# A change to a kernel

A Trainium2 kernel in raw Bass. Each change is traced through the code before it is run; then its result is given, and at the end why.

## The inputs

From the reference program:

~~~python
kernel_name = 'mk_gps_d2_gnn_r16_a80ff8'
~~~

The reference program's inputs, by name, type and shape:

~~~text
x: float32 [6250, 256]
src: int32 [100000]
dst: int32 [100000]
edge_weight: float32 [100000]
L0_gnn_w1: float32 [256, 256]
L0_gnn_gamma1: float32 [256]
L0_gnn_beta1: float32 [256]
L0_gnn_w2: float32 [256, 256]
L0_gnn_eps_weight: float32 [1]
L0_gnn_gamma_h: float32 [256]
L0_gnn_beta_h: float32 [256]
L0_mix_wq: float32 [256, 256]
L0_mix_bq: float32 [256]
L0_mix_wk: float32 [256, 256]
L0_mix_bk: float32 [256]
L0_mix_wv: float32 [256, 256]
L0_mix_bv: float32 [256]
L0_mix_wo: float32 [256, 256]
L0_mix_bo: float32 [256]
L0_ffn_router_w: float32 [32, 256]
L0_ffn_router_b: float32 [32]
L0_ffn_W1: float32 [32, 256, 64]
L0_ffn_b1: float32 [32, 64]
L0_ffn_W2: float32 [32, 64, 256]
L0_ffn_b2: float32 [32, 256]
L1_gnn_W1: float32 [256, 256]
L1_gnn_b1: float32 [256]
L1_gnn_W2: float32 [256, 256]
L1_gnn_b2: float32 [256]
L1_mix_W_qk: float32 [2, 256, 256]
L1_mix_b_qk: float32 [2, 256]
L1_mix_W_v: float32 [256, 256]
L1_mix_b_v: float32 [256]
L1_mix_gamma: float32 [256]
L1_mix_beta: float32 [256]
L1_ffn_W_fx: float32 [256, 512]
L1_ffn_b_fx: float32 [512]
L1_ffn_W_x: float32 [256, 512]
L1_ffn_b_x: float32 [512]
L1_ffn_W_slice: float32 [64, 64]
L1_ffn_b_slice: float32 [64]
L1_ffn_W_q: float32 [64, 64]
L1_ffn_W_k: float32 [64, 64]
L1_ffn_W_v: float32 [64, 64]
L1_ffn_W_out: float32 [512, 256]
L1_ffn_b_out: float32 [256]
L1_ffn_temperature: float32 [1, 8, 1, 1]
~~~

## The kernel

This version passes the check below. Parts that the changes do not touch are left out, as marked.

~~~python
from contextlib import ExitStack
import concourse.bass as bass
from concourse import mybir
F32 = mybir.dt.float32
I32 = mybir.dt.int32
BF16 = mybir.dt.bfloat16
ALU = mybir.AluOpType
ACT = mybir.ActivationFunctionType
AX = mybir.AxisListType
N, E, D = 6250, 100000, 256
P = 128
C = D // P
BODY = 2 * P
FULL = N // BODY
LAST = N - FULL * BODY
NTILE = 2 * FULL + 1
# ... lines 17 to 21 left out
WIN = 128
NW = (FULL + 1) * BODY
COLS = 512
NBLK = -(-N // COLS)
FAR = 65536.0
HEADS, EXPERTS, HID = 8, 32, 64
SLICES, SDIM = 64, 64
# ... lines 29 to 31 left out
def wait(eng, sem, value, gate=None):
    if isinstance(value, int):
        if value > 0:
            eng.wait_ge(sem, value)
        return
    eng.wait_ge(sem, value)
    if gate is not None:
        eng.sem_inc(gate, 1)
# ... lines 40 to 43 left out
def rows(ap, i, tiles, width=None):
# ... lines 45 to 62 left out
                def _(pool):
                    for s in self.sems:
                        pool.sem_clear(s)
        self.ctx.close()
    def sem(self, name):
        if name in POOL_DMA:
            return self.pool_dma(name)
        s = self.ctx.enter_context(self.nc.semaphore(name + self.tag))
        self.sems.append(s)
        return s
# ... lines 73 to 88 left out
        self.first, self.last = n == 0, n == FULL
        self.tiles = (LAST,) if self.last else (P, P)
        self.w, self.k, self.wt = self.tiles[0], len(self.tiles), sum(self.tiles)
def pipeline(eng, *steps):
    for p in range(FULL + 1 + max(lag for _, lag in steps)):
        for step, lag in steps:
            if 0 <= p - lag <= FULL:
                step(Unit(p - lag))
def free(eng, sem, u, step=1, gate=None):
    wait(eng, sem, (u.n - (SLOTS - 1)) * step, gate)
class Slots:
    def __init__(self, st, name, shape, dt=F32, dma=None):
# ... lines 101 to 105 left out
    def part(self, u):
        return self.buf[u.j][0:u.w, 0:u.k, :]
    def load(self, eng, u, src):
        eng.dma_start(self.part(u), rows(src, u.n, u.tiles)).then_inc(self.sem[u.j], 16)
    def store(self, eng, u, dst, width=None):
        eng.dma_start(rows(dst, u.n, u.tiles), self.part(u) if width is None else self.buf[u.j][0:u.w, 0:u.k, 0:width]).then_inc(self.sem[u.j], 16)
    def landed(self, eng, u, gate=None, of=1):
        wait(eng, self.sem[u.j], 16 * of * (u.r + 1), gate)
    def sent(self, eng, u, gate=None):
# ... lines 115 to 118 left out
class PipedNorm:
    def __init__(self, st, tag, src, width=D, dma="pool", xn=None):
# ... lines 121 to 128 left out
        self.gate = st.sem("norm_gate" + tag)
# ... lines 130 to 140 left out
    def root(self, pool, u, gate):
        wait(pool, self.ve_done, u.n + 1, gate)
        free(pool, self.xn_done, u, gate=gate)
# ... lines 144 to 172 left out
                def load(dst, src):
                    sp.dma_start(dst, src, allow_slow_non_contiguous=True).then_inc(wld, 16)
                    nload[0] += 1
# ... lines 176 to 314 left out
def stage_front(nc, kit, a, d):
    k = kit
    with Stage(nc, kit) as st:
# ... lines 318 to 323 left out
        one_done, turned, xnT_done, key_psum, z_done, e_done, kf_done, sum_done, gsp, gpool = (
            st.sem(n) for n in "one_done turned xnT_done key_psum z_done e_done kf_done sum_done gsp gpool".split())
        with nc.Block() as block:
            @block.sync
            def _(sp):
                def load(u):
                    free(sp, nm.xn_done, u, gate=gsp)
                    x.load(sp, u, a["x"])
                pipeline(sp, (load, 0))
            @block.gpsimd
            def _(pool):
                def store(u):
                    wait(pool, nm.xn_done, u.n + 1, gpool)
                    nm.xn.store(pool, u, d.xn, D)
                pipeline(pool, (lambda u: nm.root(pool, u, gpool), 0), (store, 1))
                nm.xn.all_sent(pool)
# ... lines 340 to 362 left out
            def _(act):
# ... lines 364 to 368 left out
                def exp(u):
# ... lines 370 to 375 left out
            def _(pe):
                pe.wait_ge(one_done, SLOTS)
                def turn(u):
                    wait(pe, nm.xn_done, u.n + 1)
                    wait(pe, xnT_done, u.n)
                    pe_turn(k, pe, k.bank[0], nm.xn[u], u.tiles, turned)
                def sums(u):
# ... lines 383 to 443 left out
def tile_rows(ap, i, w):
    return ap[bass.ds(i * P, w), :]
# ... lines 446 to 449 left out
class Side:
    XN = 3
    longest, follows = 1, False
    def __init__(self, st, a, d):
        self.st, self.k, self.a, self.d = st, st.kit, a, d
        self.xnT = st.sb("side_xnT", [P, C, P])
        self.loaded = [st.sem(f"side_loaded{j}") for j in range(self.XN)]
        self.turned, self.xnT_done = st.sem("side_turned"), st.sem("side_xnT_done")
        self.sp, self.act, self.dve, self.pe = (self.move, 0), {2: [(self.copy_xnT, 0)]}, {}, {0: [(self.turn, 0)]}
        self.make()
    def engine(self, sp=None, act=None, dve=None, pe=None):
        self.e_sp, self.e_act, self.e_dve, self.e_pe = sp, act, dve, pe
# ... lines 462 to 465 left out
    def turn(self, i, w):
        pe, k = self.e_pe, self.k
        self.has_loaded(pe, i)
        wait(pe, self.xnT_done, i)
        for c in range(C):
            ins = pe.transpose(k.bank[2][:, c * P:c * P + w], self.xn[self.slot(i)][0:w, c * P:(c + 1) * P], k.ident[0:w, 0:w])
        ins.then_inc(self.turned, 1)
    def copy_xnT(self, i, w):
        act = self.e_act
        wait(act, self.turned, i + 1)
        wait(act, self.xnT_read, i)
        act.activation(self.xnT[:, :, 0:w], chunks(self.k.bank[2])[:, :, 0:w], ACT.Copy).then_inc(self.xnT_done, 1)
    def sp_end(self, sp):
        pass
class LinearAttention(Side):
    def make(self):
        st = self.st
# ... lines 483 to 492 left out
        (self.q_psum, self.e_done, self.q_done, self.nrm_psum, self.nr_done, self.qn_done, self.mix_psum,
         self.s_done, self.back, self.half, self.xm_done, self.sent) = (
            st.sem("side_" + n) for n in "q_psum e_done q_done nrm_psum nr_done qn_done mix_psum s_done back half xm_done sent".split())
# ... lines 496 to 500 left out
    def engine(self, sp=None, act=None, dve=None, pe=None):
# ... lines 502 to 504 left out
    def move(self, i, w):
        sp, d = self.e_sp, self.d
        wait(sp, self.xm_done, i - self.XN + 1)
        sp.dma_start(self.xn[self.slot(i)][0:w, :], tile_rows(d.xn, i, w)).then_inc(self.loaded[self.slot(i)], 16)
        sp.dma_start(self.x[self.slot(i)][0:w, :], tile_rows(self.a["x"], i, w)).then_inc(self.loaded[self.slot(i)], 16)
# ... lines 510 to 515 left out
    def send(self, i):
        sp, d, w = self.e_sp, self.d, width(i)
        sp.wait_ge(self.xm_done, i + 1)
        sp.dma_start(tile_rows(d.xm, i, w), self.xm[0:w, :]).then_inc(self.sent, 16)
# ... lines 520 to 532 left out
    def exp(self, i, w):
# ... lines 534 to 561 left out
    def mix(self, i, w):
# ... lines 563 to 576 left out
    def turn_back(self, i, w):
# ... lines 578 to 580 left out
        for c in range(C):
            ins = pe.transpose(k.bank[6][0:w, c * P:(c + 1) * P], self.s[:, c, 0:w], k.ident[:])
# ... lines 583 to 591 left out
class KeySums(Side):
    def make(self):
        st = self.st
        self.loads = 1
        self.xn = [st.sb(f"side_xn{j}", [P, D + 1]) for j in range(self.XN)]
        self.z = st.sb("side_z", [P, D])
        (self.k_psum, self.z_done, self.e_done, self.summed, self.one) = (st.sem("side_" + n) for n in "k_psum z_done e_done summed one".split())
        self.xnT_read = self.k_psum
        self.pe.update({4: [(self.keys, 0)], 6: [(self.sum, 1)]})
        self.act.update({13: [(self.exp, 0)]})
        self.dve.update({(1, "a"): [(self.add_bias, 0)]})
    def engine(self, sp=None, act=None, dve=None, pe=None):
# ... lines 604 to 607 left out
    def move(self, i, w):
        sp = self.e_sp
        wait(sp, self.summed, i - self.XN + 1)
        sp.dma_start(self.xn[self.slot(i)][0:w, 0:D], tile_rows(self.d.xn, i, w)).then_inc(self.loaded[self.slot(i)], 16)
    def keys(self, i, w):
        pe, k = self.e_pe, self.k
        wait(pe, self.xnT_done, i + 1)
        wait(pe, self.z_done, i)
        for c in range(C):
            ins = pe.matmul(k.bank[3][0:w, 0:D], self.xnT[:, c, 0:w], k.wkv1[:, c, 0:D], start=(c == 0), stop=(c == C - 1))
        ins.then_inc(self.k_psum, 1)
    def add_bias(self, i, w):
        dve, k = self.e_dve, self.k
        wait(dve, self.k_psum, i + 1)
        wait(dve, self.summed, i)
        dve.tensor_tensor(self.z[0:w, :], k.bank[3][0:w, 0:D], k.bkv1[0:w, 0:D], ALU.add).then_inc(self.z_done, 1)
    def exp(self, i, w):
        act = self.e_act
        wait(act, self.z_done, i + 1)
        act.activation(self.z[0:w, :], self.z[0:w, :], ACT.Exp).then_inc(self.e_done, 1)
    def sum(self, i, w):
        pe, k = self.e_pe, self.k
        if i == 0:
            pe.wait_ge(self.one, self.XN)
        wait(pe, self.e_done, i + 1)
        for c in range(C):
# ... lines 634 to 640 stand in the diff
        self.d = d
        self.xn = [st.sb(f"side_xn{j}", [P, D]) for j in range(self.XN)]
        self.x = [st.sb(f"side_x{j}", [P, D]) for j in range(self.XN)]
        self.loaded = [st.sem(f"side_loaded{j}") for j in range(self.XN)]
        self.xnT = k.ks[:]
        self.h = [chunks(k.wq0[:, c, :]) for c in range(C)]
# ... lines 647 to 664 stand in the diff
    def has_loaded(self, eng, i):
        eng.wait_ge(self.loaded[i % self.XN], 32 * (i // self.XN + 1))
    def x3(self, i, w):
        return self.k.accT[0:w, :, i * P:(i + 1) * P]
    def heads(self, t, w):
        return t[0:w, :].rearrange("p (h g) -> p h g", g=SLICES)
    def over(self, t, w):
        return t[0:w, :].rearrange("p (h a) -> p h a", a=1).to_broadcast([w, HEADS, SLICES])
    def move(self, i, w):
        sp, d, j = self.e_sp, self.d, i % self.XN
        wait(sp, self.x3_done, i - self.XN + 1)
        sp.dma_start(self.xn[j][0:w, :], tile_rows(d.xn, i, w)).then_inc(self.loaded[j], 16)
        sp.dma_start(self.x[j][0:w, :], tile_rows(d.x2, i, w)).then_inc(self.loaded[j], 16)
        if i >= self.SENT:
# ... lines 679 to 691 stand in the diff
        wait(dve, self.mixed, i - 1)
        dve.tensor_tensor(self.h[i % 2][:, :, 0:w], k.accT[:, :, at], over_halves(k.dinv[:, at], w), ALU.mult).then_inc(self.scaled, 1)
    def relu(self, i, w):
        act, k, h = self.e_act, self.k, self.h[i % 2]
        wait(act, self.scaled, i + 1)
        for c in range(C):
            ins = act.activation(h[:, c, 0:w], h[:, c, 0:w], ACT.Relu, bias=k.bg2c[:, c:c + 1])
        ins.then_inc(self.h_done, 1)
    def turn2(self, i, w):
        pe, k = self.e_pe, self.k
# ... lines 702 to 704 left out
        for c in range(C):
            ins = pe.transpose(k.bank[2][:, c * P:c * P + w], self.xn[i % self.XN][0:w, c * P:(c + 1) * P], k.ident[0:w, 0:w])
        ins.then_inc(self.turned2, 1)
    def copy_xnT2(self, i, w):
        act = self.e_act
        wait(act, self.turned2, i + 1)
        wait(act, self.mixed, i)
        act.activation(self.xnT[:, :, 0:w], chunks(self.k.bank[2])[:, :, 0:w], ACT.Copy).then_inc(self.xnT_done, 1)
    def mix(self, i, w):
        pe, k = self.e_pe, self.k
# ... lines 715 to 718 left out
        for c in range(C):
            ins = pe.matmul(k.bank[2][0:w, c * P:(c + 1) * P], self.h[i % 2][:, c, 0:w], k.ident[:], start=False, stop=(c == C - 1))
        ins.then_inc(self.mixed, 1)
    def combine(self, i, w):
        dve, k, j, x3 = self.e_dve, self.k, i % self.XN, self.x3(i, w)
# ... lines 724 to 735 left out
    def root(self, i, w):
        act, k = self.e_act, self.k
# ... lines 738 to 740 left out
    def normalise(self, i, w):
        dve, x3, xn3 = self.e_dve, self.x3(i, w), self.xn3[i % self.LG]
# ... lines 743 to 746 left out
        wait(dve, self.summed, i - self.LG + 1)
        dve.tensor_scalar(xn3[0:w, :].rearrange("p (c n) -> p c n", c=C), x3, self.mv[0:w, 0:1], self.rs[0:w, :], ALU.subtract, ALU.mult).then_inc(self.xn3_done, 1)
    def turn3(self, i, w):
        pe, k = self.e_pe, self.k
        wait(pe, self.xn3_done, i + 1)
        for c in range(C):
            ins = pe.transpose(k.bank[2][:, c * P:c * P + w], self.xn3[i % self.LG][0:w, c * P:(c + 1) * P], k.ident[0:w, 0:w])
        ins.then_inc(self.turned3, 1)
    def copy_xnT3(self, i, w):
        act = self.e_act
        wait(act, self.turned3, i + 1)
        wait(act, self.lg_psum, i - 1)
        act.activation(self.xnT3[i % 2][:, :, 0:w], chunks(self.k.bank[2])[:, :, 0:w], ACT.Copy).then_inc(self.xnT3_done, 1)
    def logits(self, i, w):
# ... lines 761 to 766 stand in the diff
    def below_max(self, i, w):
# ... lines 768 to 774 stand in the diff
        wait(dve, self.mx_done, i + 1)
        dve.tensor_tensor(self.heads(lg, w), self.heads(lg, w), self.over(mx, w), ALU.subtract).then_inc(self.sub_done, 1)
    def exp(self, i, w):
        act, lg = self.e_act, self.lg[i % self.LG]
        wait(act, self.sub_done, i + 1)
        act.activation(lg[0:w, :], lg[0:w, :], ACT.Exp).then_inc(self.e_done, 1)
    def weights(self, i, w):
        dve, lg = self.e_dve, self.lg[i % self.LG]
        wait(dve, self.e_done, i + 1)
        wait(dve, self.sw_done, i)
        dve.tensor_reduce(self.tot[0:w, :], self.heads(lg, w), AX.X, ALU.add).then_inc(self.tot_done, 1)
        wait(dve, self.tot_done, 2 * i + 1)
        dve.reciprocal(self.tot[0:w, :], self.tot[0:w, :]).then_inc(self.tot_done, 1)
        wait(dve, self.tot_done, 2 * i + 2)
        dve.tensor_tensor(self.heads(lg, w), self.heads(lg, w), self.over(self.tot, w), ALU.mult).then_inc(self.sw_done, 1)
    def sums(self, i, w):
        pe, k, lg = self.e_pe, self.k, self.lg[i % self.LG]
        wait(pe, self.sw_done, i + 1)
        last = i == NTILE - 1
        for q in range(HEADS * SLICES // P):
            sw = lg[0:w, q * P:(q + 1) * P]
# ... lines 796 to 801 stand in the diff
    GW = D + 1 if count else D
    SW = GW + 1 if count else D
    with Stage(nc, kit) as st:
        side = side_of(st, a, d)
        g = [st.sb(f"g{r}", [P, GT, GW]) for r in range(RING)]
        m = [st.sb(f"m{r}", [P, GT, P]) for r in range(ONEHOTS)]
        eq = [st.sb(f"eq{r}", [P, GT, P], BF16) for r in range(ONEHOTS)]
        s = [st.sb(f"s{h}", [P, SW]) for h in range(2)]
        drow = st.sb("drow", [P, P], I32)
# ... lines 811 to 813 left out
        eq_done, m_done, multiplied, copied, window_turned, acc_added, ones_set = (
            st.sem(n) for n in ("eq_done", "m_done", "multiplied", "copied", "window_turned", "acc_added", "ones_set"))
        blank, cleared, row_loaded, dup_done, idx_done, weighted, row_done, scattered, at_loaded, at_turned = (
            st.sem(n) for n in ("blank", "cleared", "row_loaded", "dup_done", "idx_done", "weighted", "row_done", "scattered", "at_loaded", "at_turned"))
        gsp, gact, gpool, fetched = st.sem("gsp"), st.sem("gact"), st.sem("gpool"), st.pool_dma("fetched")
# ... lines 819 to 833 left out
        def main_act(act):
            def copy(n):
                wait(act, multiplied, n + 1)
                wait(act, window_turned, n - 1)
                act.activation(s[n % 2][:], k.bank[n % 2][:, 0:SW], ACT.Copy).then_inc(copied, 1)
            for i in range(ROUNDS):
                for slot in range(2 * GT):
                    if slot == 1 and 0 < i <= NB:
                        copy(2 * i - 1)
                    if slot == 9 and i < NB:
                        copy(2 * i)
                    at_step(side.act, slot, i)
        def main_dve(dve):
            def prepare(n):
# ... lines 848 to 852 left out
                dve.tensor_tensor(eq[r][:], k.iota[:].rearrange("p (a n) -> p a n", a=1).to_broadcast([P, GT, P]),
                                  k.rel_f[:, e].rearrange("p (u a) -> p u a", a=1).to_broadcast([P, GT, P]), ALU.is_equal).then_inc(eq_done, 1)
                wait(dve, eq_done, n + 1)
                dve.tensor_tensor(m[r][:], eq[r][:], k.ew_f[:, e].rearrange("p (u a) -> p u a", a=1).to_broadcast([P, GT, P]), ALU.mult).then_inc(m_done, 1)
            def finish(n):
# ... lines 858 to 863 left out
                at = k.accT[:, :, bass.ds(base, WIN)]
                dve.tensor_tensor(at, chunks(k.bank[7]), at, ALU.add).then_inc(acc_added, 1)
# ... lines 866 to 880 left out
        def main_pe(pe):
            def turn_window(n):
                wait(pe, copied, n + 1)
# ... lines 884 to 889 left out
            def tile(n, u):
                r, o, b = n % RING, n % ONEHOTS, k.bank[n % 2]
                if u == 0:
                    wait(pe, m_done, n + 1)
                    wait(pe, copied, n - 1)
# ... lines 895 to 925 left out
        def general_sp(sp):
# ... lines 927 to 929 left out
            def body(t):
                wait(sp, m_done, t, gsp)
                wait(sp, dup_done, 2 * t, gsp)
# ... lines 933 to 935 left out
            def back(t):
                wait(sp, acc_added, t, gsp)
                sp.dma_start(gw, tile_rows(d.acc, t, P)).then_inc(at_loaded, 16)
            tiles_of_nodes(sp, back)
        def general_pool(pool):
            pool.wait_ge(cleared, 16 * NTILE)
            def body(t):
                wait(pool, idx_done, t + 1, gpool)
                wait(pool, weighted, t, gpool)
                pool.indirect_dma_start(gx, None, table, bass.IndirectOffsetOnAxis(ap=gidx[:], axis=0)).then_inc(fetched, 16)
                wait(pool, row_done, t + 1, gpool)
                wait(pool, scattered, 16 * t, gpool)
                pool.indirect_dma_start(d.acc, bass.IndirectOffsetOnAxis(ap=sidx[:], axis=0), r, None,
                                        bounds_check=N - 1, oob_is_err=False, compute_op=ALU.add).then_inc(scattered, 16)
            tiles_of_edges(pool, body)
            pool.wait_ge(scattered, 16 * NET)
        def general_act(act):
            def body(t):
# ... lines 954 to 957 left out
                act.activation(gw[:, D + 1:AW], k.ones[:, 0:1], ACT.Copy).then_inc(weighted, 1)
            tiles_of_edges(act, body)
        def general_dve(dve):
# ... lines 961 to 980 left out
            def back(t):
# ... lines 982 to 986 left out
                at = k.accT[:, :, bass.ds(t * P, w)]
# ... lines 988 to 1022 left out
            def _(sp):
                side.engine(sp=sp)
                def general(eng):
                    general_sp(eng)
                    main_sp(eng)
                either(sp, main_sp, general)
                side.sp_end(sp)
            @block.gpsimd
            def _(pool):
                either(pool, main_pool, general_pool)
            @block.scalar
            def _(act):
                side.engine(act=act)
                def general(eng):
                    general_act(eng)
                    sides(side.act)
                either(act, main_act, general)
            @block.vector
            def _(dve):
                side.engine(dve=dve)
                either(dve, main_dve, general_dve)
            @block.tensor
            def _(pe):
                side.engine(pe=pe)
                either(pe, main_pe, general_pe)
# ... lines 1048 to 1066 left out
        def _(act):
            act.wait_ge(s1, 1)
            act.activation(sd[:], mv[:, :, 1], ACT.Sqrt, bias=kit.eps[:]).then_inc(s2, 1)
def block_of(i):
    at = i * COLS
    return at, min(COLS, N - at)
def stage_gnn_first(nc, kit, a, d):
    k = kit
    with Stage(nc, kit) as st:
# ... lines 1076 to 1090 left out
        with nc.Block() as block:
# ... lines 1092 to 1095 left out
                def load(dst, src):
                    sp.dma_start(dst, src, allow_slow_non_contiguous=True).then_inc(wld, 16)
                    nload[0] += 1
# ... lines 1099 to 1129 left out
            def _(pe):
                for i in range(NBLK):
                    at, w = block_of(i)
# ... lines 1133 to 1159 left out
            def _(act):
                for i in range(NBLK):
                    at, w = block_of(i)
# ... lines 1163 to 1175 left out
            def _(dve):
                for i in range(NBLK):
                    at, w = block_of(i)
# ... lines 1179 to 1193 left out
                    if 0 <= h < HEADS:
                        at = slice(h * SLICES, (h + 1) * SLICES)
# ... lines 1196 to 1219 left out
def stage_gnn_second(nc, kit, a, d):
    k = kit
    with Stage(nc, kit) as st:
# ... lines 1223 to 1227 left out
        with nc.Block() as block:
            @block.sync
            def _(sp):
                for i in range(NBLK):
                    at, w = block_of(i)
                    wait(sp, kept, i - 1)
                    sp.dma_start(nb[i % 2][:, 0:w], bcast_rows(d.deg[1, at:at + w], w)).then_inc(n_loaded[i % 2], 16)
                    if i == 1:
                        sp.dma_start(k.dinv[:, 0:N], bcast_rows(d.deg[0, 0:N], N)).then_inc(spread, 16)
                sp.wait_ge(spread, 16)
            @block.scalar
            def _(act):
                for i in range(NBLK):
                    at, w = block_of(i)
                    wait(act, u_done, i - 1)
                    for c in range(C):
                        ins = act.activation(hT[i % 2][:, c, 0:w], k.accT[:, c, at:at + w], ACT.Relu, bias=k.t1[:, c:c + 1], scale=k.s1[:, c:c + 1])
                    ins.then_inc(h_done, 1)
            @block.vector
            def _(dve):
                for i in range(NBLK + 1):
                    if i < NBLK:
                        at, w = block_of(i)
# ... lines 1251 to 1255 left out
                    if i > 0:
                        at, w = block_of(i - 1)
# ... lines 1258 to 1262 left out
            def _(pe):
                for i in range(NBLK):
                    at, w = block_of(i)
                    wait(pe, h_done, i + 1)
                    wait(pe, kept, i - 1)
                    for o in range(C):
                        for c in range(C):
                            ins = pe.matmul(k.bank[2 * (i % 2) + o][:, 0:w], k.w2T[:, c, o * P:(o + 1) * P], hT[i % 2][:, c, 0:w], start=(c == 0), stop=(c == C - 1))
                    ins.then_inc(u_done, 1)
        coefficients(nc, st, kit, stats, k.ghc, k.behc, k.s2, k.t2, "2")
class Kept:
# ... lines 1274 to 1277 left out
    def part(self, u):
        return self.view(u)[0:u.w, 0:u.k, :]
def own_rows(k):
    return Kept(lambda u: k.accT[:, :, u.n * BODY:(u.n + 1) * BODY])
def stage_route(nc, kit, a, d):
    k = kit
    LASTT = NTILE - 1
    PART = 13
    with Stage(nc, kit) as st:
# ... lines 1287 to 1292 left out
        r_done, back, x1_done, turned, xnT_done, lg_psum, lg_done, blanked = (
            st.sem(n) for n in "r_done back x1_done turned xnT_done lg_psum lg_done blanked".split())
        gpool = st.sem("gpool")
        with nc.Block() as block:
            @block.sync
            def _(sp):
                def load(u):
                    free(sp, x1_done, u)
                    xm.load(sp, u, d.xm)
                def store(u):
                    wait(sp, x1_done, u.n + 1)
                    x1.store(sp, u, d.x1)
                pipeline(sp, (load, 0), (store, 2))
                x1.all_sent(sp)
            @block.gpsimd
            def _(pool):
                pipeline(pool, (lambda u: nm.root(pool, u, gpool), 1))
            @block.scalar
            def _(act):
                def relu(u):
# ... lines 1313 to 1322 left out
            def _(dve):
# ... lines 1324 to 1332 left out
                def logits(u):
# ... lines 1334 to 1339 left out
            def _(pe):
# ... lines 1341 to 1347 left out
                def turn(u):
                    wait(pe, nm.xn_done, u.n + 1)
                    wait(pe, xnT_done, u.n - 1)
                    pe_turn(k, pe, k.bank[u.n % 2], nm.xn[u], u.tiles, turned)
# ... lines 1352 to 1368 left out
        before = st.sb("before", [P, EXPERTS])
# ... lines 1370 to 1380 left out
        with nc.Block() as block:
            @block.tensor
            def _(pe):
                pe.wait_ge(s1, 6)
                for b, (t, n) in enumerate(cuts):
                    ins = pe.matmul(k.bank[b][:, 0:n * EXPERTS], k.ones[:], flat(one)[:, t * EXPERTS:(t + n) * EXPERTS], start=True, stop=True)
                ins.then_inc(counted, 1)
                for b, (t, n) in enumerate(cuts):
                    ins = pe.matmul(k.bank[4 + b][:, 0:n * EXPERTS], k.upper[:], flat(one)[:, t * EXPERTS:(t + n) * EXPERTS], start=True, stop=True)
                ins.then_inc(placed, 1)
            @block.vector
            def _(dve):
# ... lines 1393 to 1411 left out
                last = run[:, :, LASTT]
# ... lines 1413 to 1431 left out
                for h in range(2):
                    at = slice(h * half, (h + 1) * half)
# ... lines 1434 to 1438 left out
            def _(pool):
                pool.wait_ge(slot_done, 1)
                for t in range(NTILE):
                    w = width(t)
                    pool.indirect_dma_start(d.xs, bass.IndirectOffsetOnAxis(ap=k.slot_i[0:w, t:t + 1], axis=0), k.accT[0:w, t % 2, t // 2 * BODY:(t // 2 + 1) * BODY], None).then_inc(sent, 16)
                pool.wait_ge(sent, 16 * NTILE)
def stage_experts(nc, kit, a, d):
    k = kit
    DEEP = 4
    with Stage(nc, kit) as st:
# ... lines 1449 to 1458 left out
        ones_set, turned, xT_done, hid, h_done, out_psum, y_done = (st.sem(n) for n in "ones_set turned xT_done hid h_done out_psum y_done".split())
        def tiles(eng, *steps):
# ... lines 1461 to 1464 left out
        with nc.Block() as block:
# ... lines 1466 to 1479 left out
            def _(pe):
                pe.wait_ge(ones_set, 2)
                def turn(t):
                    r, j = t % DEEP, t % 2
                    wait(pe, x_loaded[r], 16 * (t // DEEP + 1))
                    wait(pe, xT_done, t - 1)
                    for c in range(C):
                        ins = pe.transpose(k.bank[j][:, c * P:(c + 1) * P], xt[r][:, c::C], k.ident[:])
                    ins.then_inc(turned, 1)
# ... lines 1489 to 1503 left out
            def _(dve):
                for j in range(2):
                    dve.memset(hT[j][HID:HID + 1, :], 1.0).then_inc(ones_set, 1)
                def copy_xT(t):
                    wait(dve, turned, t + 1)
                    wait(dve, hid, t - 1)
                    dve.tensor_copy(xT[t % 2][:], chunks(k.bank[t % 2])).then_inc(xT_done, 1)
                tiles(dve, (copy_xT, 0))
# ... lines 1512 to 1525 left out
            def _(pool):
                def send(t):
                    wait(pool, y_done, t + 1)
                    pool.dma_start(d.ys[t * P:(t + 1) * P, :], y[t % DEEP][:]).then_inc(sent[t % DEEP], 16)
                tiles(pool, (send, 0))
                for j in range(DEEP):
                    pool.wait_ge(sent[j], 16 * (SORTED // DEEP))
def stage_second_front(nc, kit, a, d):
    k = kit
    with Stage(nc, kit) as st:
# ... lines 1536 to 1542 left out
        x2_done, turned, xnT_done, t_psum, t_done, t_turned, own_done, key_psum, max_done, gsp, gpool, gact, gdve = (
            st.sem(n) for n in "x2_done turned xnT_done t_psum t_done t_turned own_done key_psum max_done gsp gpool gact gdve".split())
        with nc.Block() as block:
            @block.sync
            def _(sp):
                def load(u):
                    free(sp, x2_done, u, gate=gsp)
                    x1.load(sp, u, d.x1)
# ... lines 1551 to 1560 left out
            def _(pool):
                def gather(u):
                    free(pool, x2_done, u, gate=gpool)
                    for j, w in enumerate(u.tiles):
                        pool.indirect_dma_start(y[j][u][0:w, :], None, d.ys, bass.IndirectOffsetOnAxis(ap=k.slot_i[0:w, 2 * u.n + j:2 * u.n + j + 1], axis=0)).then_inc(y[j].sem[u.j], 16)
                def store(u):
                    wait(pool, t_done, u.n + 1, gpool)
                    t.store(pool, u, d.t1)
                pipeline(pool, (gather, 0), (lambda u: nm.root(pool, u, gpool), 1), (store, 3))
                t.all_sent(pool)
# ... lines 1571 to 1608 left out
            def _(pe):
                def turn(u):
                    wait(pe, nm.xn_done, u.n + 1)
                    wait(pe, xnT_done, u.n)
                    pe_turn(k, pe, k.bank[0], nm.xn[u], u.tiles, turned)
# ... lines 1614 to 1646 left out
            def _(pe):
                pe.wait_ge(s1, 3)
                for c in range(C):
                    ins = pe.matmul(k.bank[0][:, c * P:(c + 1) * P], mb[:, c, :], k.ident[:], start=True, stop=True)
                ins.then_inc(s2, 1)
# ... lines 1652 to 1698 left out
            def _(act):
                act.wait_ge(s1, 11)
                act.activation(sd[:], mv[:, :, 1], ACT.Sqrt, bias=k.eps[:]).then_inc(s2, 1)
# ... lines 1702 to 1720 left out
def stage_conv_between(nc, kit, a, d):
    k = kit
    with Stage(nc, kit) as st:
# ... lines 1724 to 1726 left out
        scaled, hT_done, t_psum, t_done, t_turned, own_done, gsp, gact = (st.sem(n) for n in "scaled hT_done t_psum t_done t_turned own_done gsp gact".split())
        with nc.Block() as block:
            @block.vector
            def _(dve):
                def scale(u):
                    free(dve, hT_done, u)
                    dve.tensor_tensor(u_[u][:, :, 0:u.wt], k.accT[:, :, bass.ds(u.n * BODY, u.wt)], over_halves(k.dinv[:, bass.ds(u.n * BODY, u.wt)], u.wt), ALU.mult).then_inc(scaled, 1)
                def own(u):
                    wait(dve, t_turned, u.n + 1)
                    dve.tensor_copy(k.accT[:, :, bass.ds(u.n * BODY, u.wt)], halves(k.bank[3][:])[:, :, 0:u.wt]).then_inc(own_done, 1)
                pipeline(dve, (scale, 0), (own, 2))
            @block.scalar
            def _(act):
                def relu(u):
# ... lines 1741 to 1754 left out
            def _(pe):
                def product(u):
                    wait(pe, hT_done, u.n + 1)
                    free(pe, t_done, u)
                    for j, w in enumerate(u.tiles):
                        for c in range(C):
                            ins = pe.matmul(k.bank[u.j][0:w, j * D:(j + 1) * D], hT[u][:, c, j * P:j * P + w], k.wg2[:, c, :], start=(c == 0), stop=(c == C - 1))
                    ins.then_inc(t_psum, 1)
                def turn_t(u):
                    wait(pe, t_done, u.n + 1)
                    wait(pe, own_done, u.n)
                    pe_turn(k, pe, k.bank[3], t[u], u.tiles, t_turned)
                pipeline(pe, (product, 0), (turn_t, 2))
            @block.sync
            def _(sp):
                def store(u):
                    wait(sp, t_done, u.n + 1, gsp)
                    t.store(sp, u, d.t2)
                pipeline(sp, (store, 0))
                t.all_sent(sp)
def stage_heads(nc, kit, a, d):
    k = kit
    HS = HEADS * SLICES
    NC4 = HS // P
    with Stage(nc, kit) as st:
# ... lines 1780 to 1783 left out
        with nc.Block() as block:
            @block.vector
            def _(dve):
                for c in range(NC4):
                    dve.tensor_copy(Tt[:, c, 0:D], k.bank[3 + c // 2][:, c % 2 * D:(c % 2 + 1) * D])
                dve.tensor_copy(Tt[:, :, D], k.bank[5][:, 0:NC4]).then_inc(t_read, 1)
                dve.wait_ge(t_turned, 1)
                for c in range(C):
                    dve.tensor_copy(T[:, c, :], k.bank[c][:])
                dve.tensor_copy(norm[:], k.bank[2][0:1, :]).then_inc(t_out, 1)
            @block.tensor
            def _(pe):
                pe.wait_ge(t_read, 1)
                for c in range(NC4):
                    for o in range(C):
                        pe.transpose(k.bank[o][:, c * P:(c + 1) * P], Tt[:, c, o * P:(o + 1) * P], k.ident[:])
                    ins = pe.transpose(k.bank[2][0:1, c * P:(c + 1) * P], Tt[:, c, D:D + 1], k.ident[:])
                ins.then_inc(t_turned, 1)
        wide = [SLICES, HEADS, SDIM]
        tokT, qT, kT, vv, at, atT, oT, rn = (st.sb(n, wide) for n in "tokT qT kT vv at atT oT rn".split())
# ... lines 1804 to 1806 left out
        (raw_psum, tok_done, qkv_psum, qk_done, v_done, att_psum, max_done, sub_done, exp_done, tot_done,
         att_turned, atT_done, o_psum, oT_done, m_psum, m_done, moved) = (
            st.sem(n) for n in ("raw_psum tok_done qkv_psum qk_done v_done att_psum max_done sub_done exp_done tot_done "
# ... lines 1810 to 1815 left out
        with nc.Block() as block:
            @block.tensor
            def _(pe):
# ... lines 1819 to 1844 left out
                for j in range(2):
                    for q in range(HEADS // 2):
                        ins = pe.matmul(b[2 * (1 - j) + q // 2][0:SLICES, (q % 2) * D:(q % 2 + 1) * D], oT[:, 2 * q + 1 - j, :], k.wout[:, 2 * q + 1 - j, :], start=True, stop=True)
                    ins.then_inc(m_psum, 1)
            @block.vector
            def _(dve):
# ... lines 1851 to 1861 left out
                dve.tensor_tensor(at[:], by_head(b[5]), each(peak), ALU.subtract).then_inc(sub_done, 1)
                dve.wait_ge(exp_done, 1)
                dve.tensor_reduce(tot[:], at[:], AX.X, ALU.add).then_inc(tot_done, 1)
                dve.wait_ge(att_turned, 1)
                dve.tensor_copy(atT[:], by_head(b[6])).then_inc(atT_done, 1)
                dve.wait_ge(tot_done, 1)
                dve.reciprocal(tot[:], tot[:]).then_inc(tot_done, 1)
                dve.wait_ge(o_psum, 1)
                dve.tensor_copy(oT[:], by_head(b[7])).then_inc(oT_done, 1)
                dve.wait_ge(tot_done, 2)
                over = lambda q, j: tot[:, 4 * q + j:4 * q + j + 3:2].rearrange("p (h a) -> p h a", a=1).to_broadcast([SLICES, 2, D])
                for j, sem_at in ((1, 1), (0, 2)):
                    dve.wait_ge(m_psum, sem_at)
                    for q in range(2):
                        to = odd[:, 2 * q:2 * q + 2, :] if j else k.mout[0:SLICES, 2 * q:2 * q + 2, :]
                        ins = dve.tensor_tensor(to, b[2 * j + q][0:SLICES, :].rearrange("p (h n) -> p h n", h=2), over(q, j), ALU.mult)
                    ins.then_inc(m_done, 1)
            @block.scalar
            def _(act):
                act.wait_ge(qkv_psum, 2)
                act.activation(kT[:], by_head(b[3]), ACT.Copy).then_inc(qk_done, 1)
                act.wait_ge(qkv_psum, 3)
                act.activation(vv[:], by_head(b[4]), ACT.Copy).then_inc(v_done, 1)
                act.wait_ge(sub_done, 1)
                act.activation(at[:], at[:], ACT.Exp, scale=SDIM ** -0.5).then_inc(exp_done, 1)
            @block.sync
            def _(sp):
                sp.wait_ge(m_done, 1)
                sp.dma_start(k.mout[SLICES:2 * SLICES, :, :], odd[:]).then_inc(moved, 16)
                sp.wait_ge(moved, 16)
def stage_out(nc, kit, a, d, out):
    k = kit
# ... lines 1894 to 1963 stand in the diff
        k, d = Kit(), Kit()
        k.ctx, k.stages = ctx, 0
        def sb(name, shape, dt=F32):
            return ctx.enter_context(nc.sbuf_tensor(name, shape, dt))
        def dram(name, shape, dt=F32):
            return nc.dram_tensor("d_" + name, shape, dt).ap()
        k.bank = [ctx.enter_context(nc.psum_tensor(f"bank{b}", [P, 512], F32)) for b in range(8)]
        d.xn = dram("xn", [N, D])
        d.xm = dram("xm", [N, D])
        d.xs = dram("xs", [SORTED * P, D])
        d.ys = dram("ys", [SORTED * P, D])
        d.x1 = dram("x1", [N, D])
        d.t1 = dram("t1", [N, D])
# ... lines 1977 to 1983 stand in the diff
        k.tri = sb("tri", [P, P])
        k.hmask = sb("hmask", [P, P])
        k.ones = sb("ones", [P, P])
        k.iota_i = sb("iota_i", [P, P], I32)
        k.iota = sb("iota", [P, P])
        k.eps = sb("eps", [P, 1])
        k.mhalf = sb("mhalf", [P, 2])
        k.wq0 = sb("wq0", [P, C, D])
# ... lines 1992 to 2031 left out
        k.wkv1 = sb("wkv1", [P, C, 2 * D])
# ... lines 2033 to 2042 left out
        k.bout = sb("bout", [P, D])
# ... lines 2044 to 2059 left out
        k.mout = k.wkv1[:].rearrange("p c (h n) -> p (c h) n", n=D)
# ... lines 2061 to 2080 left out
~~~

## The check

Each version is built for the chip and then run in the instruction-level simulator with its race detector on. The run must end, and the outputs must be finite and agree with the reference within bounds. A version can fail by a data race, a semaphore race, a deadlock, NaN or inf, wrong values, a read of memory that it has not written, or a refusal by the build. The simulator fills memory that was never written with NaN and refuses most reads of bytes that still belong to an earlier tile. The race detector takes semaphore waits and drains, with what follows from them, as order. Queue order serves between TensorE's matmuls and transposes, except in the row-tile case below; on another engine it does not order a compute instruction's write after an earlier compute instruction's read, whatever the distance. It also counts as data races, when nothing orders them, two engines on one PSUM bank and 32-partition quadrant, reads included; two matmuls from different row tiles of one tiling mode into one bank and quadrant; and two Pool instructions in which different Q7 cores both read or both write the same 16 partitions, the cores being counted from each operand's start partition. A wait on an engine's compute instruction covers its earlier compute instructions. Most reads of SBUF or PSUM bytes last written under another tensor's name are refused, padding included.

## Change 1, to the kernel above

~~~diff
--- before.py
+++ after.py
@@ -634,7 +634,7 @@
             ins = pe.matmul(k.bank[4 + c][:, 0:D + 1], self.z[0:w, c * P:(c + 1) * P], self.xn[self.slot(i)][0:w, :], start=(i == 0), stop=(i == NTILE - 1))
         ins.then_inc(self.summed, 1)
 class Slices:
-    XN, LG, SENT = 4, 4, 6
+    XN, LG, SENT = 4, 4, 7
     longest, follows = 5, True
     def __init__(self, st, a, d):
         k = self.k = st.kit
@@ -647,18 +647,19 @@
         self.xn3 = [w[:, c, :] for w in (k.wg1, k.wg2) for c in range(C)]
         self.xnT3 = [chunks(k.m0[:, c, :]) for c in range(C)]
         self.lg = [st.sb(f"side_lg{j}", [P, HEADS * SLICES]) for j in range(self.LG)]
-        self.stored = [st.sem(f"side_stored{j}") for j in range(self.LG)]
+        self.swT = [k.wkv1[:, j, :].rearrange("p (q n) -> p q n", n=P) for j in range(2)]
+        self.stored = [st.sem(f"side_stored{j}") for j in range(2)]
         self.stat, self.mv, self.rs, self.sd = st.sb("side_stat", [P, C, 6]), st.sb("side_mv", [P, 2]), st.sb("side_rs", [P, 1]), st.sb("side_sd", [P, 1])
         self.mx = [st.sb(f"side_mx{j}", [P, HEADS]) for j in range(2)]
         self.tot = st.sb("side_tot", [P, HEADS])
         (self.scaled, self.h_done, self.turned2, self.xnT_done, self.mixed, self.x3_half, self.x3_done, self.stat_done, self.mv_done, self.sd_done, self.rs_done,
          self.xn3_done, self.turned3, self.xnT3_done, self.lg_psum, self.lg_done, self.mx_done, self.sub_done, self.e_done,
-         self.tot_done, self.sw_done, self.summed) = (
+         self.tot_done, self.sw_done, self.summed, self.sw_turned, self.swT_done) = (
             st.sem("side_" + n) for n in ("scaled h_done turned2 xnT_done mixed x3_half x3_done stat_done mv_done sd_done rs_done "
                                           "xn3_done turned3 xnT3_done lg_psum lg_done mx_done sub_done e_done "
-                                          "tot_done sw_done summed").split())
-        self.pe = {2: [(self.sums, 5)], 6: [(self.turn3, 3)], 9: [(self.turn2, 2)], 11: [(self.logits, 3)], 13: [(self.mix, 2)]}
-        self.act = {0: [(self.root, 3)], 5: [(self.exp, 4)], 6: [(self.relu, 2)], 7: [(self.copy_xnT3, 3)], 10: [(self.copy_xnT2, 2)]}
+                                          "tot_done sw_done summed sw_turned swT_done").split())
+        self.pe = {2: [(self.sums, 5)], 4: [(self.turn_sw, 5)], 6: [(self.turn3, 3)], 9: [(self.turn2, 2)], 11: [(self.logits, 3)], 13: [(self.mix, 2)]}
+        self.act = {0: [(self.root, 3)], 5: [(self.copy_swT, 5), (self.exp, 4)], 6: [(self.relu, 2)], 7: [(self.copy_xnT3, 3)], 10: [(self.copy_xnT2, 2)]}
         self.dve = {(0, "a"): [(self.below_max, 4), (self.combine, 3)], (0, "b"): [(self.normalise, 3), (self.scale, 2)], (1, "b"): [(self.weights, 4)]}
     def engine(self, sp=None, act=None, dve=None, pe=None):
         self.e_sp, self.e_act, self.e_dve, self.e_pe = sp, act, dve, pe
@@ -679,13 +680,13 @@
             self.send(i - self.SENT)
     def send(self, i):
         sp, w = self.e_sp, width(i)
-        sp.wait_ge(self.sw_done, i + 1)
-        sp.dma_start(tile_rows(self.d.sw, i, w), self.lg[i % self.LG][0:w, :]).then_inc(self.stored[i % self.LG], 16)
+        sp.wait_ge(self.swT_done, i + 1)
+        sp.dma_start(self.d.swT[i * P:(i + 1) * P, :].rearrange("p (q n) -> p q n", n=P)[:, :, 0:w], self.swT[i % 2][:, :, 0:w]).then_inc(self.stored[i % 2], 16)
     def sp_end(self, sp):
         for i in range(NTILE - self.SENT, NTILE):
             self.send(i)
-        for j in range(self.LG):
-            sp.wait_ge(self.stored[j], 16 * ((NTILE - 1 - j) // self.LG + 1))
+        for j in range(2):
+            sp.wait_ge(self.stored[j], 16 * ((NTILE - 1 - j) // 2 + 1))
     def scale(self, i, w):
         dve, k = self.e_dve, self.k
         at = slice(i * P, i * P + w)
@@ -761,6 +762,7 @@
         pe, k = self.e_pe, self.k
         wait(pe, self.xnT3_done, i + 1)
         wait(pe, self.lg_done, i)
+        wait(pe, self.swT_done, i - 1)
         for c in range(C):
             ins = pe.matmul(k.bank[6][0:w, :], self.xnT3[i % 2][:, c, 0:w], k.wxs[:, c, :], start=(c == 0), stop=(c == C - 1))
         ins.then_inc(self.lg_psum, 1)
@@ -768,7 +770,7 @@
         dve, k, lg, mx = self.e_dve, self.k, self.lg[i % self.LG], self.mx[i % 2]
         wait(dve, self.lg_psum, i + 1)
         wait(dve, self.summed, i - self.LG + 1)
-        wait(dve, self.stored[i % self.LG], 16 * (i // self.LG))
+        wait(dve, self.sw_turned, i - self.LG + 1)
         dve.tensor_tensor(lg[0:w, :], k.bank[6][0:w, :], k.bxs[0:w, :], ALU.add).then_inc(self.lg_done, 1)
         wait(dve, self.lg_done, i + 1)
         dve.tensor_reduce(mx[0:w, :], self.heads(lg, w), AX.X, ALU.max).then_inc(self.mx_done, 1)
@@ -796,6 +798,18 @@
             pe.matmul(k.bank[3 + q // 2][:, q % 2 * D:(q % 2 + 1) * D], sw, self.xn3[i % self.LG][0:w, :], start=(i == 0 and q % 2 == 0), stop=last and q % 2 == 1)
             ins = pe.matmul(k.bank[5][:, q:q + 1], sw, k.ones[0:w, 0:1], start=(i == 0 and q == 0), stop=last and q == HEADS * SLICES // P - 1)
         ins.then_inc(self.summed, 1)
+    def turn_sw(self, i, w):
+        pe, k, lg = self.e_pe, self.k, self.lg[i % self.LG]
+        wait(pe, self.sw_done, i + 1)
+        wait(pe, self.lg_done, min(i + 2, NTILE))
+        for q in range(HEADS * SLICES // P):
+            ins = pe.transpose(k.bank[6][:, q * P:q * P + w], lg[0:w, q * P:(q + 1) * P], k.ident[0:w, 0:w])
+        ins.then_inc(self.sw_turned, 1)
+    def copy_swT(self, i, w):
+        act = self.e_act
+        wait(act, self.sw_turned, i + 1)
+        wait(act, self.stored[i % 2], 16 * (i // 2))
+        act.activation(self.swT[i % 2][:, :, 0:w], self.k.bank[6][:].rearrange("p (q n) -> p q n", n=P)[:, :, 0:w], ACT.Copy).then_inc(self.swT_done, 1)
 def stage_aggregate(nc, kit, a, d, table, side_of, count=False):
     k = kit
     RING, ONEHOTS = 4, 3
@@ -1894,70 +1908,52 @@
     HS = HEADS * SLICES
     NC4 = HS // P
     with Stage(nc, kit) as st:
-        sw = Slots(st, "sw", [P, 2, HS], dma="sp")
-        swT = Slots(st, "swT", [P, 2, NC4, P])
+        swT = Slots(st, "swT", [P, 2, HS], dma="sp")
         y = Slots(st, "y", [P, 2, D], dma="pool")
-        turned, copied, swT_done, y_psum, a_done, y_done, gsp, gpool = (st.sem(n) for n in "turned copied swT_done y_psum a_done y_done gsp gpool".split())
-        four = lambda bank: bank[:].rearrange("p (c n) -> p c n", c=NC4)
+        y_psum, a_done, y_done, gpool = (st.sem(n) for n in "y_psum a_done y_done gpool".split())
         with nc.Block() as block:
             @block.sync
             def _(sp):
                 def load(u):
-                    free(sp, turned, u, gate=gsp)
-                    sw.load(sp, u, d.sw)
+                    free(sp, y_psum, u)
+                    at = u.n * BODY
+                    if u.last:
+                        cut = lambda t: t.rearrange("p (q n) -> p q n", n=P)[:, :, 0:LAST]
+                        sp.dma_start(cut(swT[u][:, 0, :]), cut(d.swT[at:at + P, :])).then_inc(swT.sem[u.j], 16)
+                    else:
+                        sp.dma_start(swT[u][:], d.swT[at:at + BODY, :].rearrange("(j p) n -> p j n", p=P)).then_inc(swT.sem[u.j], 16)
                 pipeline(sp, (load, 0))
             @block.gpsimd
             def _(pool):
                 def store(u):
                     wait(pool, y_done, u.n + 1, gpool)
                     y.store(pool, u, out)
-                pipeline(pool, (store, 1))
+                pipeline(pool, (store, 0))
                 y.all_sent(pool)
-            @block.scalar
-            def _(act):
-                def copy(u):
-                    wait(act, turned, u.n + 1)
-                    free(act, y_psum, u)
-                    act.activation(swT[u][:, 0, :, 0:u.w], four(k.bank[0])[:, :, 0:u.w], ACT.Copy).then_inc(swT_done, 1)
-                pipeline(act, (copy, 0))
             @block.vector
             def _(dve):
-                def copy(u):
-                    if u.k == 2:
-                        wait(dve, turned, u.n + 1)
-                        free(dve, y_psum, u)
-                        dve.tensor_copy(swT[u][:, 1, :, :], four(k.bank[1])).then_inc(copied, 1)
                 def add(u):
                     wait(dve, y_psum, u.n + 1)
                     y.sent(dve, u)
-                    for j, w in enumerate(u.tiles):
-                        ins = dve.tensor_tensor(y[u][0:w, j, :], k.bank[2 + j][0:w, 0:D], k.bout[0:w, :], ALU.add)
-                    ins.then_inc(a_done, 1)
+                    b = k.bank[4 + u.n % 4]
+                    dve.tensor_tensor(y.part(u), b[0:u.w, 0:u.k * D].rearrange("p (j d) -> p j d", d=D),
+                                      k.bout[0:u.w, :].rearrange("p (a d) -> p a d", a=1).to_broadcast([u.w, u.k, D]), ALU.add).then_inc(a_done, 1)
                     wait(dve, a_done, u.n + 1)
                     for j, w in enumerate(u.tiles):
                         t = 2 * u.n + j
                         ins = dve.tensor_tensor(chunks(y[u][:, j, :])[0:w, :, :], chunks(y[u][:, j, :])[0:w, :, :], k.accT[0:w, :, t * P:(t + 1) * P], ALU.add)
                     ins.then_inc(y_done, 1)
-                pipeline(dve, (copy, 0), (add, 1))
+                pipeline(dve, (add, 0))
             @block.tensor
             def _(pe):
-                def turn(u):
-                    sw.landed(pe, u)
-                    wait(pe, swT_done, u.n)
-                    wait(pe, copied, u.n)
+                def product(u):
+                    swT.landed(pe, u)
+                    wait(pe, a_done, u.n - 3)
                     for j, w in enumerate(u.tiles):
                         for c in range(NC4):
-                            ins = pe.transpose(k.bank[j][:, c * P:c * P + w], sw[u][0:w, j, c * P:(c + 1) * P], k.ident[0:w, 0:w])
-                    ins.then_inc(turned, 1)
-                def product(u):
-                    wait(pe, swT_done, u.n + 1)
-                    wait(pe, copied, min(u.n + 1, FULL) if isinstance(u.n, int) else u.n + 1)
-                    wait(pe, a_done, u.n)
-                    for j, w in enumerate(u.tiles):
-                        for c in range(NC4):
-                            ins = pe.matmul(k.bank[2 + j][0:w, 0:D], swT[u][:, j, c, 0:w], k.mout[:, c, :], start=(c == 0), stop=(c == NC4 - 1))
+                            ins = pe.matmul(k.bank[4 + u.n % 4][0:w, j * D:(j + 1) * D], swT[u][:, j, c * P:c * P + w], k.mout[:, c, :], start=(c == 0), stop=(c == NC4 - 1))
                     ins.then_inc(y_psum, 1)
-                pipeline(pe, (turn, 0), (product, 1))
+                pipeline(pe, (product, 0))
 def build(nc, a, out):
     HS = HEADS * SLICES
     with ExitStack() as ctx:
@@ -1977,7 +1973,7 @@
         d.t2 = dram("t2", [N, D])
         d.x2 = dram("x2", [N, D])
         d.dst = dram("dst", [NG * GE], I32)
-        d.sw = dram("sw", [N, HS], F32)
+        d.swT = dram("swT", [NTILE * P, HS], F32)
         d.deg = dram("deg", [2, NTILE * P])
         d.acc = dram("acc", [NTILE * P, AW], F32)
         k.ident = sb("ident", [P, P])
~~~

### Trace

1. Diff, hunk by hunk.
 - `SENT` 6 to 7.
 - `Slices.__init__`: adds two views `swT[j]` of `k.wkv1[:, j, :]`; `stored` shrinks from 4 semaphores to 2; adds `sw_turned` and `swT_done`; adds PE step `turn_sw` (slot 4, lag 5) and ScalarE step `copy_swT` (slot 5, lag 5, ahead of `exp`).
 - `send`/`sp_end`: store `swT[i % 2]` to `d.swT`.
 - `logits`: new wait on `swT_done`.
 - `below_max`: waits `sw_turned` instead of `stored`.
 - New `turn_sw` (PE writes bank 6) and `copy_swT` (ScalarE reads bank 6, writes `wkv1`).
 - `stage_out`: loads already transposed slices; PE turn and both copies removed; products go to banks 4 to 7; one wide bias add; lags become 0.
 - `d.sw [N, HS]` becomes `d.swT [NTILE * P, HS]`.

2. Constants. FULL = 6250 // 256 = 24, LAST = 106, NTILE = 49, HS = 512, NC4 = 4. A bank is 512 fp32. A `swT` view is [128, 4, 128] over the 512 floats of `wkv1[:, j, :]`, an exact fit.

3. Who else uses `wkv1`? `KeySums.keys` reads `k.wkv1[:, c, 0:D]`, in another side. `k.mout` is a view of the same tensor, written in `stage_heads` from `m_done` and `moved`. `stage_heads` consumes banks 3 to 5, the sums of this side, so it is later. The stores reading `swT` are awaited in `sp_end`, before `mout` is written. Other aliases of `wkv1` would stand in omitted lines of `build`; no printed line shows a live one.

4. `stored` counts. `move(i)` sends i-7 for i = 7..48, tiles 0..41; `sp_end` sends 42..48. All 49 are sent once. Even tiles number 25 and (48 - 0) // 2 + 1 = 25; odd 24 and 47 // 2 + 1 = 24. `copy_swT(t)` waits `stored[t % 2]` at 16 * (t // 2): t=2 gives 16, t=3 gives 16, t=48 gives 384 = 24 earlier even stores. Send t waits `swT_done` t+1, hence starts only after copy t, which awaited store t-2. No two DMAs share one semaphore in flight, so the partial-increment hazard that the Trainium skill's DMA page describes does not arise.

5. Bank 6 between logits and turn. In round r, PE does `turn_sw(r-5)` at slot 4 and `logits(r-3)` at slot 11. For tile t the last logits before the turn is t+1 (round t+4). `turn_sw` waits `lg_done` at t+2, so DVE has read logits t+1. First: t=0 in round 5, needs 2. Last: t=47 and t=48 both need min(...) = 49. The add in `below_max` increments `lg_done` once per tile, so 49 is reachable. The reduce that follows reads `lg`, not the bank.

6. Bank 6 between copy and next logits. `logits(i)` waits `swT_done` i-1, copy of tile i-2. In round i+3 the turn issued at slot 4 was tile i-2. Example i=20: round 23, turn 18, wait 19 = copies 0..18. It closes. The next DVE read of bank 6 follows these logits, so DVE and ScalarE do not read the bank together.

7. The tail: does `turn_sw(48)` overwrite bank 6 while `copy_swT(47)` reads it? `logits(48)` is in round 51, `turn_sw(47)` in 52, `turn_sw(48)` in 53, with no logits between and no explicit wait on `swT_done`. The other waits: `sw_done` 49 comes from `weights(48)`, which waits `e_done` 49 from `exp(48)`. In round 52 ScalarE slot 5 runs `copy_swT(47)` first and then `exp(48)`, as the list is `[(self.copy_swT, 5), (self.exp, 4)]`. A wait on `exp(48)` covers the earlier copy, under the check's rule. The chain copy 47, exp 48, weights 48, turn 48 orders it.

8. Reuse of `lg`. `below_max(i)` writes `lg[i % 4]` after `summed` i-3 and `sw_turned` i-3, both readers of tile i-4. For i=4 both need 1, supplied in round 5 while `below_max(4)` is in round 8. The DMA no longer reads `lg`, so dropping the `stored` wait is sound.

9. Deadlock through DVE: PE slot 4 in round r waits `below_max(r-4)`, DVE step (0,"a") of round r. Could a main step ahead of it need a later PE slot? `combine(r-3)` is in the same (0,"a") list and `root(r-3)` at ScalarE slot 0 feeds `normalise`; the waits inside `root` are omitted, but its statistics come from `combine` by the names. ScalarE's `copy(2r-1)` at slot 1 is behind `root`, so `turn_window(2r-1)` already came after (0,"a"), and DVE cannot have needed that window before it. PE slot 6 already waits for (0,"b") of the same round. The slots of the main steps on PE and DVE are left out.

10. Deadlock through SP: `copy_swT(t)` in round r = t+5 needs send t-2, made in `move(r)`. That move waits `x3_done` r-3, tile r-4 combined in round r-1; the send waits `swT_done` r-6, tile r-7 copied in round r-2. Neither depends on round r. For t=2: `move(7)` sends tile 0 after copy 0 of round 5. For t=44, send 42 is in `sp_end`, after the main loop. What `main_sp` waits for around `move` is left out; the slack is thinner than before, but the printed waits form no cycle.

11. ScalarE slot 5 waits `sw_turned` from PE slot 4 of the same round; earlier PE slots wait only on ScalarE slot 1 or earlier rounds in printed lines. `logits` at slot 11 waits ScalarE slot 5. The direction is forward.

12. Operand legality. The transposes take `lg[0:w, 128]` with `ident[0:w, 0:w]` and write [128, w] fp32 in one bank. The activation reads and writes [128, 4, w], one PSUM source to SBUF. The last tile copies and sends columns 0:106 of each chunk, so no unwritten PSUM or SBUF byte is read.

13. `stage_out` load. Units 0..23 read rows 256n to 256n+255, fully written by tiles 2n and 2n+1, w=128. Unit 24 reads rows 6144..6271 of 6272, columns 0:106 of each chunk, exactly what was stored. One DMA gives 16 on its slot, which is what `landed` expects. `free(sp, y_psum, u)` covers the unit SLOTS earlier; the dropped gate acts only when the wait value is not an int, and `pipeline` yields ints.

14. Products. Unit n uses bank 4 + n % 4 and waits `a_done` n-3, so unit n-4 has been read. Unit 4 waits 1, unit 24 waits 21. The second group's start clears the bank's bits, but the first group (j=0) is complete, and its data is not cleared. Weights `swT[:, j, c*P:c*P+w]` against `mout[:, c, :]` contract the same 128 slice columns as before.

15. Add. Input [w, k, 256] from one bank, bias broadcast to [w, k, 256], output `y.part(u)` of that shape. One PSUM input only. Unit 24 has w=106, k=1. The in-place adds wait `a_done`; the store waits `y_done`. Removed waits on `turned`, `copied` and `swT_done` go with their blocks. SBUF shrinks in this stage and does not grow in the other.

16. Weighing. The riskiest new access is `turn_sw(48)` writing bank 6 after `copy_swT(47)`; it is closed by `exp(48)` following the copy and reaching PE through `sw_done`. The remaining doubt is the omitted main loops (step 9, 10) and omitted aliases of `wkv1`. No printed line yields a fault, so the forecast is a pass.

Verdict before the run: it passes the check (chance of passing: 80 in 100).

### Result

The version passed the check. It also gave the right result on a Trainium2 chip.

## Why change 1 passed

A near version produced NaN or inf:

~~~text
NonfiniteError: d_swT has 11264 nan elements, 17.1875%
~~~

From that version to this one:

~~~diff
--- before.py
+++ after.py
@@ -1917,6 +1917,10 @@
                 def load(u):
                     free(sp, y_psum, u)
-                    at, n = 2 * u.n * P, u.k
-                    sp.dma_start(swT[u][:, 0:n, :], d.swT[at:at + n * P, :].rearrange("(j p) n -> p j n", p=P)).then_inc(swT.sem[u.j], 16)
+                    at = u.n * BODY
+                    if u.last:
+                        cut = lambda t: t.rearrange("p (q n) -> p q n", n=P)[:, :, 0:LAST]
+                        sp.dma_start(cut(swT[u][:, 0, :]), cut(d.swT[at:at + P, :])).then_inc(swT.sem[u.j], 16)
+                    else:
+                        sp.dma_start(swT[u][:], d.swT[at:at + BODY, :].rearrange("(j p) n -> p j n", p=P)).then_inc(swT.sem[u.j], 16)
                 pipeline(sp, (load, 0))
             @block.gpsimd
~~~

The easiest break is at the last tile, where `d.swT` is padded. Tile 48 has `w` = 106, and `send` stores only `[:, :, 0:w]` of each 128-column chunk. The tensor has `NTILE * P` rows, so columns 106 to 127 of each chunk in rows 6144 to 6271 are never written. In `stage_out`, the `u.last` branch loads through `cut`, which stops at `0:LAST`, and the products read only `c * P:c * P + w`.

The near version loaded whole rows for every unit. For unit 24, that is 128 x 512 = 65536 elements, of which 128 x 4 x 22 = 11264 were never written. This is exactly the message's 11264 and 17.1875%. It failed at the load itself, although no product used the padding. The deciding rule comes from the check and the message: unwritten memory holds NaN, and a DMA load of it counts even where the values are never used.

Bank 6 is the other delicate place. `turn_sw` waits `lg_done` to `min(i + 2, NTILE)`, `logits` waits `swT_done` to `i - 1`, and the final turn is ordered through `copy_swT(47)`, `exp(48)`, `weights(48)` and `sw_done`. No run of a version without these waits is given.

The trace in hindsight. The forecast was right. Step 13 decided it: unit 24 loads "columns 0:106 of each chunk, exactly what was stored", which is the difference from the near version. Step 12 had matched the store. The riskiest access named in step 16, the bank 6 tail, is sound but is not what the near version tests. Steps 3, 9 and 10 rested on left-out lines: other aliases of `wkv1`, the waits inside `root`, and the order of the main loops. The pass settles in the simulator that the slots form no cycle and that no live alias of `wkv1` spoils the outputs. The correct result on the chip shows only that the run there was right.

To carry over. When a store to a padded DRAM tensor covers only the valid columns of the last tile, check that every later load cuts the same columns in each chunk, even if the arithmetic ignores the padding.
